# A change to a kernel

A Trainium2 kernel in raw Bass. Each change is traced through the code before it is run; then its result is given, and at the end why.

## The inputs

From the reference program:

~~~python
kernel_name = 'mk_cond_resid_d4_seqx_r4_9c0c0f'
~~~

The reference program's inputs, by name, type and shape:

~~~text
x: float32 [32, 64, 512]
itok_B_1_198: int32 [32]
itok_B_0_3: int32 [32]
itok_B_0_6: int32 [32]
itok_Bx257_0_4111: int32 [32, 257]
itok_B_37_3939: int32 [32]
L0_cond_weights: float32 [200, 64, 64]
L1_cond_W_base: float32 [512, 512]
L1_cond_Wt: float32 [512, 512]
L1_cond_A: float32 [4, 16, 512]
L1_cond_B_w: float32 [4, 512, 16]
L1_cond_Wp: float32 [512, 512]
L1_cond_scaling: float32 [4]
L2_cond_W: float32 [512, 512]
L2_cond_A: float32 [8, 16, 512]
L2_cond_Bm: float32 [8, 512, 16]
L2_cond_scalings: float32 [8]
L3_cond_Wq: float32 [512, 512]
L3_cond_Wk: float32 [256, 512]
L3_cond_Wv: float32 [256, 512]
L3_cond_Wo: float32 [512, 512]
L3_cond_q_norm_scale: float32 [64]
L3_cond_k_norm_scale: float32 [64]
L3_cond_k_blocks: float32 [4112, 4, 16, 64]
L3_cond_v_blocks: float32 [4112, 4, 16, 64]
~~~

## The kernel

This version passes the check below. Parts that the changes do not touch are left out, as marked.

~~~python
from contextlib import ExitStack
import numpy as np
import concourse.bass as bass
from concourse import mybir
F32 = mybir.dt.float32
F32R = mybir.dt.float32r
ARENA = 26880
I32 = mybir.dt.int32
U32 = mybir.dt.uint32
ALU = mybir.AluOpType
ACT = mybir.ActivationFunctionType
AX = mybir.AxisListType
NB, T, D, HD = 32, 64, 512, 64
NPAIR = 16
NG = 4
# ... lines 16 to 19 left out
RS, RP, RT, RW = 4, 4, 4, 4
# ... lines 21 to 25 left out
MAGIC = 12582912.0
TWO_PI = 2.0 * np.pi
C1 = 6.28125
C2 = float(np.float32(np.round((TWO_PI - C1) * 2.0 ** 20) / 2.0 ** 20))
C3 = float(np.float32(TWO_PI - C1 - C2))
# ... lines 31 to 36 left out
        at += w
    return at
NCF = _columns(CF, [("ident", 128), ("band", 320), ("iotac", 256), ("la", 160), ("lb", 160), ("iota16", 16),
                    ("eps", 1), ("inv", 32), ("t", 1), ("e", 1), ("e64", 1), ("m16", 1), ("val", 1), ("m16b", 1), ("valb", 1)])
NCI = _columns(CI, [("cond", 16), ("kvtok", 16), ("idx1", 32), ("idx2", 32), ("kvall", 32), ("kvw", 1),
                    ("c", 1), ("b257", 1)])
# ... lines 43 to 50 stand in the diff
            front += [(("win",), 6)]
        if G == 3:
            front += [(("winT",), 6)]
        front += [(("x3", G, o), o) for o in range(4)]
        if G == 1:
            front += [(("io",), 4), (("spA",), 6), (("spB",), 7), (("bw",), 5)]
        for p in range(4 * G, 4 * G + 4):
            front += [(("kv", p), 4 + p % 4)]
            if p == 5:
                front += [(("kill",), 3)]
# ... lines 61 to 64 left out
    turned = [("qt", 0), ("kt", 0, 0), ("kt", 0, 1)]
# ... lines 66 to 75 left out
    for key, bank in front:
        table[key] = (bank, times[bank])
        times[bank] += 1
    for banks, uses in (((0, 1), score), ((4, 5, 6, 7), turned), ((2,), outs), ((3,), wide)):
        for i, key in enumerate(uses):
            bank = banks[i % len(banks)]
            table[key] = (bank, times[bank])
            times[bank] += 1
    return table
SEMS = (
    "x1", "u1", "vt", "d12", "u12", "v12", "vu", "z1", "z2", "x3", "kv", "q", "qt", "io", "bw", "kill", "win", "winT",
# ... lines 87 to 94 stand in the diff
) + tuple(f"{k}{s}{h}{c}" for k in ("old", "patch") for s in range(RO) for h in range(2) for c in range(2))
def program(nc, X, W0, WB, WT, AT, BT, WP, W2, A2, V2D, WQKV, WO, KV, TBL, CFD, CID, FSD, SCR, SCRQ, out):
    ctx = ExitStack()
    with ctx:
        S = {name: ctx.enter_context(nc.semaphore("s_" + name)) for name in SEMS}
        def sb(name, shape, dt=F32):
# ... lines 101 to 103 left out
        def at_(*key):
            return psum[PS[key][0]]
        def bank(*key):
            return S[f"b{PS[key][0]}"]
        def out_of(*key):
            return S[f"b{PS[key][0]}"], PS[key][1] + 1
        cf = sb("cf", [128, NCF])
        ci = sb("ci", [128, NCI], I32)
        fs = sb("fs", [128, NFS])
        def c(name, p0=0, p1=128):
            a, b = CF[name]
            return cf[p0:p1, a:b]
        def cint(name, p0=0, p1=128):
            a, b = CI[name]
            return ci[p0:p1, a:b]
# ... lines 119 to 121 left out
        ident = c("ident")
        x3T = sb("x3T", [128, 4, 2048])
        sc = sb("sc", [128, 2, 512])
        tr_ = sb("tr_", [128, RW, 2, 2, 32])
# ... lines 126 to 131 left out
        sq = sb("sq", [128, 2, 512])
        yy = sb("yy", [128, 512])
        t1 = sb("t1", [128, 512])
        t2 = sb("t2", [128, 512])
        ss = sb("ss", [128, 2, 8])
        gg = sb("gg", [128, 4, 2, 32])
        nt = sb("nt", [128, 2, 512])
        nq = sb("nq", [128, 2, 512])
        thr = sb("thr", [128, 32])
        nmx = sb("nmx", [128, 128])
# ... lines 142 to 144 left out
        inw = sb("inw", [128, 16], U32)
# ... lines 146 to 154 left out
        d12 = halves("d12", 0, [128, 4, 512])
        x1 = halves("x1", 4096, [128, 4, 512])
        x3 = halves("x3", 8192, [128, 4, 512])
        wkv = halves("wkv", 12288, [128, 4, 512])
        u1 = halves("u1", 16384, [128, 4, 128])
        u12 = halves("u12", 17408, [128, 4, 128])
        v12 = halves("v12", 18432, [128, 512])
        vu = halves("vu", 19456, [128, 128])
        v2 = halves("v2", 19712, [128, 512])
        zs = place("zs", 20736, [128, 512], F32R)
        z2 = halves("z2", 21248, [128, 512])
# ... lines 166 to 180 left out
        rs = place("rs", 22144, [128, 2, 256])
# ... lines 182 to 184 left out
        xs = x3T[:, :, 1536:2048]
# ... lines 186 to 189 left out
        d1r = slot(1)
        d2r = slot(2)
        last = slot(3).rearrange("p a n -> p (a n)")
        w0 = last[:, 0:1024].rearrange("p (a b n) -> p a b n", a=2, b=4)
        u2r = last[:, 1024:1536].rearrange("p (k n) -> p k n", k=4)
# ... lines 195 to 199 left out
        E = tmp[0:32, 0:672].rearrange("p (i b) -> p i b", b=32)
# ... lines 201 to 206 left out
        idx = x3T[:, 3, 512:1024]
        rows = tmp[0:32, 1664:1920]
        win = tmq[0:32, 1344:1664]
        wine = tmq[0:32, 1664:1984]
# ... lines 211 to 229 left out
        PAIRS = range(NPAIR)
        KJ = [("k", p, 8 * (p // 4) + p % 4) for p in PAIRS]
        QJ = [("q", p, 8 * (p // 4) + p % 4 + 4) for p in PAIRS]
        ALL = slice(None)
        def part(t, *ix):
            return tuple(a[ix] for a in t)
        def twice(key):
            return at_(key)[:, 0:256].rearrange("p (a n) -> p a n", n=64).unsqueeze(2).to_broadcast([128, 4, 2, 64])
        @block.tensor
        def _(pe):
            mm, tr = nc.tensor.matmul, nc.tensor.transpose
# ... lines 241 to 249 left out
            def layer0(G):
                pe.wait_ge(S["x"], 16 * (G + 1))
                pe.wait_ge(S["w0"], G + 1)
                for fc in range(4):
# ... lines 254 to 257 left out
                    ins.then_inc(S["x1"])
            def factors():
# ... lines 260 to 266 left out
                ins.then_inc(S["u1"])
# ... lines 268 to 274 left out
                ins.then_inc(S["vt"])
            def products():
                pe.wait_ge(S["d1i"], 1)
                pe.wait_ge(S["d2i"], 1)
                pe.wait_ge(S["u2r"], 16)
                for i in range(4):
                    C = slice(i * 128, i * 128 + 128)
                    ps = empty("d12", i)
                    for j in range(4):
                        ins = mm(ps[:, :], d1r[:, j, C], d2r[:, j, :], start=(j == 0), stop=(j == 3))
                    ins.then_inc(S["d12"])
                    ps = empty("u12") if i == 0 else at_("u12")
# ... lines 287 to 292 stand in the diff
                    ins = mm(ps[:, :], v1T[:, j, :], d2r[:, j, :], start=(j == 0), stop=(j == 3))
                ins.then_inc(S["v12"])
                ps = empty("vu")
                for j in range(4):
                    ins = mm(ps[:, 0:128], v1T[:, j, :], u2r[:, j, :], start=(j == 0), stop=(j == 3))
                ins.then_inc(S["vu"])
            def ranks(G):
                ps = empty("z1", G)
                if G == 0:
                    pe.wait_ge(*out_of("u1"))
                for k in range(4):
                    pe.wait_ge(*out_of("x1", G, k))
                    ins = three(ps[:, :], part(u1, ALL, k, ALL), part(x1, ALL, k, ALL), k == 0, k == 3)
                ins.then_inc(S["z1"])
                ps = empty("z2", G)
                if G == 0:
# ... lines 309 to 314 stand in the diff
                mm(ps[:, :], vu[1][:, :], zs[:, :], start=False, stop=False)
                mm(ps[:, :], vu[0][:, :], zs[:, :], start=False, stop=True).then_inc(S["z2"])
            def dense(G, o):
# ... lines 318 to 327 stand in the diff
                C = slice(o * 128, o * 128 + 128)
                if o == 0:
                    if G == 0:
                        pe.wait_ge(S["v2c"], 1)
                    pe.wait_ge(S["z2c"], G + 1)
                three(at_("x3", G, o)[:, :], part(v2, ALL, C), part(z2, ALL, ALL), False, True).then_inc(S["x3"])
            def kv(p):
                G = p // 4
                C = slice((p % 4) * 128, (p % 4) * 128 + 128)
                ps = empty("kv", p)
                for k in range(4):
                    if p % 4 == 0:
                        pe.wait_ge(S["x3l"], 4 * G + k + 1)
                    ins = three(ps[:, :], part(x3, ALL, k, C), part(wkv, ALL, k, ALL), k == 0, k == 3)
                ins.then_inc(S["kv"])
            def q(p):
                C = slice((p % 4) * 128, (p % 4) * 128 + 128)
# ... lines 345 to 356 left out
            def index_old():
                pe.wait_ge(S["rows"], 1)
# ... lines 359 to 362 left out
            def index_spread():
                pe.wait_ge(S["E"], 1)
# ... lines 365 to 370 left out
                mm(ps[0:32, 8:9], E[:, 20, :], ones[:, 0:1], start=True, stop=True).then_inc(S["bw"])
            def index_kill():
                pe.wait_ge(S["cross"], 1)
# ... lines 374 to 378 left out
            def index_win():
                pe.wait_ge(S["alive"], 1)
# ... lines 381 to 384 left out
                ins.then_inc(S["win"])
            def index_winT():
                pe.wait_ge(S["wine"], 1)
                i32 = c("ident", 0, 32)[:, 0:32]
                ps = empty("winT")
# ... lines 390 to 399 stand in the diff
                    index_win()
                if G == 3:
# ... lines 402 to 411 stand in the diff
                    pe.wait_ge(S["wkv"], 1)
                if G == 1:
                    index_old()
                    index_spread()
                for p in range(4 * G, 4 * G + 4):
# ... lines 417 to 419 left out
                if G < NG - 1:
                    layer0(G + 1)
                if G == 0:
                    pe.wait_ge(S["wqc"], 1)
# ... lines 424 to 438 left out
            def scores(j):
                b, gp = j // 2, j % 2
                p, h = b // 2, b % 2
                if j % 4 == 0:
                    pe.wait_ge(*out_of("qt", p))
                pe.wait_ge(*out_of("kt", b, gp))
                ps = (empty("s", 2 * j), empty("s", 2 * j + 1))
                C = slice(gp * 256 + h * 128, gp * 256 + h * 128 + 128)
# ... lines 447 to 513 left out
        def _(act):
            copy = nc.scalar.copy
            def x1c(G):
                for fc in range(4):
                    act.wait_ge(S["x1"], 4 * G + fc + 1)
                    copy(x1[0][:, fc, :], at_("x1", G, fc)[:, :]).then_inc(S["x1h"])
            def square(kind, p, i):
                w = 256 if kind == "k" else 512
                act.wait_ge(S["kv" if kind == "k" else "q"], p + 1)
                if i >= 2:
                    act.wait_ge(S["ssum"], i - 1)
                nc.scalar.square(sq[:, i % 2, 0:w], at_("kv" if kind == "k" else "q", p)[:, 0:w]).then_inc(S["sq"])
            def root(kind, p, i):
                act.wait_ge(S["ssum"], i + 1)
                r = ss[:, i % 2, 0:4 if kind == "k" else 8]
                nc.scalar.activation(r, r, ACT.Sqrt, bias=c("eps")).then_inc(S["root"])
            def new_v(p):
                act.wait_ge(S["ky"], p + 1)
# ... lines 532 to 545 stand in the diff
            act.wait_ge(S["wqr"], 16)
            for k in range(4):
                copy(wq[0][:, k, :], wqr[:, k, :]).then_inc(S["wqh"])
            act.wait_ge(S["ang"], 1)
            nc.scalar.activation(sc[:, 0, :], sq[:, 0, :], ACT.Sin)
            nc.scalar.activation(sc[:, 1, :], yy[:, :], ACT.Sin).then_inc(S["sincos"])
            act.wait_ge(S["sincos"], 1)
            def split_wo(i):
                act.wait_ge(S["wor"], 16 * (i + 1))
                copy(wo[0][:, 2 * i, :], wor[:, 0, :])
                copy(wo[0][:, 2 * i + 1, :], wor[:, 1, :]).then_inc(S["woh"])
            for G in range(NG):
                for o in range(4):
                    act.wait_ge(S["x3"], 4 * G + o + 1)
                    copy(x3[0][:, o, :], at_("x3", G, o)[:, :])
                    copy(x3T[:, o, G * 512:(G + 1) * 512], at_("x3", G, o)[:, :]).then_inc(bank("x3", G, o))
# ... lines 562 to 576 left out
            def qtc(p):
# ... lines 578 to 580 left out
                copy(qT[:, p % RQ, :], at_("qt", p)[:, :]).then_inc(bank("qt", p))
            def kth(b, gp):
# ... lines 583 to 586 left out
                first, last = ((0, 384), (384, 640))[h]
                copy(ks[:, p % 2, gp, first:last], at_("kt", b, gp)[:, 0:last - first]).then_inc(bank("kt", b, gp))
            def turned_p(m):
# ... lines 590 to 593 left out
                copy(PT[:, m % RT, :], at_("pt", m)[:, 0:384]).then_inc(bank("pt", m))
            def exponent(n):
                act.wait_ge(*out_of("s", n))
                if n == 0:
                    act.wait_ge(S["pzero"], 1)
# ... lines 599 to 602 left out
            def sums_o(b):
                act.wait_ge(S["rt"], b + 1)
                copy(rT[:, b % 2, :], at_("o", b)[:, 256:512]).then_inc(S["rtc"])
            def high_o(b):
                act.wait_ge(*out_of("o", b))
# ... lines 608 to 614 left out
            for j in range(NSTEP + 1):
# ... lines 616 to 619 left out
                if j >= LO and j % 2 == 0 and (j - LO) // 2 < NB:
                    high_o((j - LO) // 2)
                for g2 in range(2):
                    if j < NJ:
                        exponent(2 * j + g2)
                    if j % 2 == 0 and j // 2 + 1 < NB:
# ... lines 626 to 632 stand in the diff
                    act.wait_ge(S["f"], p + 1)
                    if p >= 2:
                        act.wait_ge(S[f"out{p % 2}"], 16 * (p // 2))
                    copy(Fo[:, p % 2, :], at_("f", p)[:, :]).then_inc(bank("f", p))
        @block.vector
        def _(dve):
# ... lines 639 to 646 left out
            def lag(ins):
                n = mark(ins)
                yield
                dve.wait_ge(S["vstep"], n)
            def go(chain, n):
                for _ in range(n):
                    next(chain, None)
            dve.wait_ge(S["ci"], 16)
            mark(v.tensor_scalar(w0i[:, :], cint("cond"), 64, None, ALU.mult))
            step(v.tensor_scalar(ti[:, 0:1], cint("kvw"), 4, None, ALU.arith_shift_right))
            mark(v.tensor_scalar(ti[:, 1:2], cint("kvw"), 15, None, ALU.bitwise_and))
            v.tensor_tensor(w0i[:, :], w0i[:, :], cint("c").to_broadcast([128, 16]), ALU.add).then_inc(S["w0i"])
            v.tensor_tensor(ti[:, 2:3], ti[:, 0:1], cint("b257"), ALU.add).then_inc(S["ti"])
# ... lines 660 to 665 stand in the diff
            mark(v.tensor_scalar(mk1[:, :], cint("idx1"), c("e64"), None, ALU.is_equal))
            mark(v.tensor_scalar(mk2[:, :], cint("idx2"), c("e"), None, ALU.is_equal))
            step(v.tensor_scalar(thr[:, :], cint("kvall"), -256.0, BIGC, ALU.add, ALU.mult))
            def blockdiag(G):
                dve.wait_ge(S[f"stage{G}"], 64)
                if G >= 2:
                    dve.wait_ge(S["x1"], 4 * (G - 2) + 4)
                for h in range(2):
                    a = slice(h * 64, h * 64 + 64)
                    idb = c("ident", h * 64, h * 64 + 64)[:, a]
                    ins = v.tensor_tensor(w0[a, G % 2, :, a], stage(G)[a, :, :],
                                          idb.unsqueeze(1).to_broadcast([64, 4, 64]), ALU.add)
                ins.then_inc(S["w0"])
            blockdiag(0)
            def low_half(t, ix, src):
                return v.tensor_tensor(t[1][ix], src, t[0][ix], ALU.subtract)
            def x1l(G):
# ... lines 683 to 708 stand in the diff
            dve.wait_ge(S["vt"], 1)
            v.tensor_copy(v1T[:, :, :].rearrange("p a (b n) -> p a b n", b=2), twice("vt")).then_inc(bank("vt"))
            dve.wait_ge(S["v2r"], 16)
            step(v.tensor_scalar(v2r, v2r, f("s2"), None, ALU.mult))
            step(v.tensor_copy(v2[0][:, :], v2r))
            v.tensor_tensor(v2[1][:, :], v2r, v2[0][:, :], ALU.subtract).then_inc(S["v2c"])
            def scaled_halves(key, cols, t, sem):
                dve.wait_ge(S[key], 1)
                v.tensor_scalar(t1[:, 0:cols], at_(key)[:, 0:cols], f("s1"), None, ALU.mult).then_inc(bank(key))
                dve.wait_ge(*out_of(key))
                step(v.tensor_copy(t[0][:, :], t1[:, 0:cols]))
                v.tensor_tensor(t[1][:, :], t1[:, 0:cols], t[0][:, :], ALU.subtract).then_inc(S[sem])
                dve.wait_ge(S[sem], 1)
            def cache_rows():
# ... lines 723 to 727 left out
                v.tensor_tensor(E, blkf.unsqueeze(2).to_broadcast([32, 21, 32]),
                                c("ident", 0, 32)[:, 0:32].unsqueeze(1).to_broadcast([32, 21, 32]), ALU.mult).then_inc(S["E"])
# ... lines 730 to 732 left out
                v.tensor_copy(kvf, rf).then_inc(S["rows"])
# ... lines 734 to 740 left out
            def match():
                dve.wait_ge(S["bw"], 1)
                v.tensor_copy(bwA, at_("bw")[:, 0:1])
                v.tensor_copy(bwB, at_("bw")[0:32, 8:9]).then_inc(bank("bw"))
                dve.wait_ge(*out_of("bw"))
                a, b_ = at_("spA"), at_("spB")
                v.tensor_scalar(MA[:, 0:320], a[:, 0:320], bwA, None, ALU.is_equal)
                v.tensor_scalar(MB[:, 0:320], a[0:32, 0:320], bwB, None, ALU.is_equal).then_inc(bank("spA"))
                v.tensor_scalar(MA[:, 320:672], b_[:, 0:352], bwA, None, ALU.is_equal)
                v.tensor_scalar(MB[:, 320:672], b_[0:32, 0:352], bwB, None, ALU.is_equal).then_inc(S["spread"])
                v.scalar_tensor_tensor(CA, b_[:, 192:352], bwA, c("la"), ALU.is_equal, ALU.mult).then_inc(S["spread"])
                v.scalar_tensor_tensor(CB, b_[0:32, 192:352], bwB, c("lb", 0, 32), ALU.is_equal, ALU.mult).then_inc(bank("spB"))
                dve.wait_ge(*out_of("spB"))
                v.tensor_copy(kvf, rf).then_inc(S["cross"])
            def survive():
                dve.wait_ge(S["kill"], 1)
                ps = at_("kill")
                step(v.tensor_scalar(tA, ps[:, 0:16], 0.0, None, ALU.is_equal))
                v.tensor_scalar(tB, ps[0:32, 16:32], 0.0, None, ALU.is_equal).then_inc(bank("kill"))
                dve.wait_ge(*out_of("kill"))
                mark(v.tensor_tensor(tA, tA, vA, ALU.mult))
                step(v.tensor_tensor(tB, tB, vB, ALU.mult))
                v.tensor_tensor(VA, tA, gA, ALU.mult)
                v.tensor_tensor(VB[:, :], tB, gB, ALU.mult).then_inc(S["alive"])
            def winners():
# ... lines 766 to 771 left out
                v.scalar_tensor_tensor(wine, win, -1.0, wine, ALU.add, ALU.add).then_inc(S["wine"])
            def indices():
                dve.wait_ge(S["winT"], 1)
# ... lines 775 to 777 left out
                v.tensor_copy(inw[0:64, :], pr[:, 0, :]).then_inc(S["inw"])
                v.tensor_copy(inw[64:128, :], pr[:, 1, :]).then_inc(bank("winT"))
            def masked_rank(s, G, mk):
                dve.wait_ge(S[s], G + 1)
                v.tensor_tensor(t1[:, :].rearrange("p (b t) -> p b t", b=8),
                                at_(s, G)[:, :].rearrange("p (b t) -> p b t", b=8),
                                mk[:, 8 * G:8 * G + 8].unsqueeze(2).to_broadcast([128, 8, 64]), ALU.mult).then_inc(bank(s, G))
                dve.wait_ge(*out_of(s, G))
            def z1c(G):
                masked_rank("z1", G, mk1)
                step(v.tensor_copy(zs[:, :], t1[:, :]))
                v.tensor_tensor(zs[64:128, :], t1[64:128, :], zs[64:128, :], ALU.subtract).then_inc(S["z1c"])
            def z2c(G):
                masked_rank("z2", G, mk2)
                step(v.tensor_copy(z2[0][:, :], t1[:, :]))
                v.tensor_tensor(z2[1][:, :], t1[:, :], z2[0][:, :], ALU.subtract).then_inc(S["z2c"])
# ... lines 794 to 797 left out
            def reduce(kind, p, i):
                nh = 4 if kind == "k" else 8
                dve.wait_ge(S["sq"], i + 1)
                v.tensor_reduce(ss[:, i % 2, 0:nh], sq[:, i % 2, 0:64 * nh].rearrange("p (h d) -> p h d", d=64), AX.X,
                                ALU.add).then_inc(S["ssum"])
            def scale(kind, p, i):
                nh = 4 if kind == "k" else 8
                r = ss[:, i % 2, 0:nh]
                dve.wait_ge(S["root"], i + 1)
                step(v.reciprocal(r, r))
                if kind == "k":
                    scaled(4, at_("kv", p), r).then_inc(S["ky"])
                    dve.wait_ge(S["ky"], p + 1)
# ... lines 811 to 816 stand in the diff
                tb = tr_[:, i % RW, :, :, :]
                y = yy[:, 0:w].rearrange("p (h a d) -> p h a d", a=2, d=32)
                dve.wait_ge(S["tr"], i + 1)
                v.tensor_tensor(t1[:, 0:w].rearrange("p (h a d) -> p h a d", a=2, d=32), y,
                                tb[:, 0, :, :].unsqueeze(1).to_broadcast([128, nh, 2, 32]), ALU.mult)
                t2v = t2[:, 0:w].rearrange("p (h a d) -> p h a d", a=2, d=32)
                v.tensor_tensor(t2v[:, :, 0, :], y[:, :, 1, :], tb[:, 1, 0, :].unsqueeze(1).to_broadcast([128, nh, 32]),
# ... lines 824 to 868 stand in the diff
            blockdiag(1)
            z2c(0)
            lows("wkvh", wkv, wkr).then_inc(S["wkv"])
            lows("wqh", wq, wqr).then_inc(S["wqc"])
            for G in range(NG):
                if G == 0:
                    chain = cache_rows()
                if G == 1:
                    chain = writers()
                if G == 2:
                    dve.wait_ge(S["win"], 1)
                    v.tensor_copy(w336, at_("win")[0:32, 0:336]).then_inc(bank("win"))
                    dve.wait_ge(*out_of("win"))
                    chain = winners()
                if G == 3:
                    indices()
                go(chain, 99)
                if G == 1:
                    dve.wait_ge(S["io"], 1)
                    v.tensor_copy(io[:, :, :].rearrange("p a b -> p (a b)"), at_("io")[:, 0:64]).then_inc(bank("io"))
                    match()
                reduce(*KJ[4 * G])
                for p in range(4 * G, 4 * G + 4):
                    if p % 4 < 3:
# ... lines 893 to 900 stand in the diff
                    blockdiag(2)
# ... lines 902 to 914 stand in the diff
            def lows_wo(i):
                dve.wait_ge(S["woh"], i + 1)
                v.tensor_tensor(wo[1][:, 2 * i, :], wor[:, 0, :], wo[0][:, 2 * i, :], ALU.subtract)
                v.tensor_tensor(wo[1][:, 2 * i + 1, :], wor[:, 1, :], wo[0][:, 2 * i + 1, :], ALU.subtract).then_inc(S["wo"])
            masked = {}
            def maskb(b):
                at = 64 * (b % 2)
# ... lines 922 to 928 stand in the diff
                if late:
                    dve.wait_ge(S["pv"], 2 * b + 2)
                    dve.wait_ge(S["rtc"], b + 1)
                    if b >= 2:
                        dve.wait_ge(S["oth"], b - 1)
                    v.tensor_tensor(On[:, b % 2, :], at_("o", b)[:, 0:256], rT[:, b % 2, :], ALU.mult).then_inc(bank("o", b))
                if 0 <= j - LV < NJ:
# ... lines 936 to 939 left out
                    v.tensor_copy(PT[:, m % RT, :], at_("pt", m)[:, 0:384]).then_inc(bank("pt", m))
                if j < NJ:
                    if j == 0:
                        dve.wait_ge(S["mask0"], 1)
                    if j % 2 == 0:
                        dve.wait_ge(S["vstep"], masked[j // 2])
                    for n in (2 * j, 2 * j + 1):
                        dve.wait_ge(S["s"], n + 1)
                        if n >= RS:
# ... lines 949 to 956 stand in the diff
                    a = j // 2 - 1
                    dve.wait_ge(S["exp"], 4 * a + 4)
                    v.reciprocal(rs[:, a % 2, :].rearrange("p (g d) -> p g d", g=4),
                                 sm[:, 4 * a:4 * a + 4].unsqueeze(2).to_broadcast([128, 4, 64])).then_inc(S["rs"])
                if late:
                    dve.wait_ge(S["oth"], b + 1)
                    v.tensor_tensor(oTd[1][:, b // 2 % 2, :, :, b % 2 * 64:b % 2 * 64 + 64],
                                    On[:, b % 2, :].rearrange("p (g h t) -> p g h t", g=2, h=2),
                                    oTd[0][:, b // 2 % 2, :, :, b % 2 * 64:b % 2 * 64 + 64], ALU.subtract).then_inc(S["otl"])
        @block.gpsimd
        def _(pool):
            g = nc.gpsimd
            off = bass.IndirectOffsetOnAxis
# ... lines 970 to 978 stand in the diff
                ins.then_inc(S["tr"])
            pool.wait_ge(S["w0i"], 1)
            for G in range(4):
                for p in range(4 * G, 4 * G + 4):
                    g.indirect_dma_start(stage(G)[:, p % 4, :], None, W0[:, :],
                                         off(ap=w0i[:, p:p + 1].bitcast(U32), axis=0)).then_inc(S[f"stage{G}"], 16)
                if G == 0:
                    pool.wait_ge(S["ti"], 1)
                    g.indirect_dma_start(blk[:, :], None, TBL[:, :],
                                         off(ap=ti[0:32, 2:3].bitcast(U32), axis=0)).then_inc(S["blk"], 16)
            def old(p):
                if p >= RO:
                    pool.wait_ge(S["pv"], 4 * (p - RO) + 4)
                for h in range(2):
                    for c_ in range(2):
                        b = 2 * p + h
                        g.indirect_dma_start(KVo[:, p % RO, h * 2 + c_, :], None, KV[:, :],
# ... lines 996 to 1017 stand in the diff
            for p in PAIRS:
                if p >= RO:
                    old(p)
                g.indirect_dma_start(KVn[:, p % 4, :], None, SCR[:, :],
                                     off(ap=inw[:, p:p + 1], axis=0)).then_inc(S[f"new{p % 4}"], 16)
                for h in range(2):
                    for c_ in range(2):
                        b = 2 * p + h
                        pool.wait_ge(S[f"old{p % RO}{h}{c_}"], 16 * (p // RO + 1))
# ... lines 1027 to 1029 left out
                if p == 0:
# ... lines 1031 to 1033 left out
                        ins = g.memset(Pp[:, r, 384:448], 0.0)
                    ins.then_inc(S["pzero"])
                    g.tensor_copy(mask[:, 0, 256:320], c("band")[:, 256:320])
                    g.tensor_copy(mask[:, 1, 0:64], c("band")[:, 256:320]).then_inc(S["mask0"])
        @block.sync
        def _(sp):
# ... lines 1040 to 1056 stand in the diff
            d(wqr, WQKV[:, :, 0:512]).then_inc(S["wqr"], 16)
            for G in range(NG):
                if G + 1 < NG:
                    sp.wait_ge(S["x1"], 4 * G + 4)
                    d(xs, X[:, G + 1, :, :]).then_inc(S["x"], 16)
                if G == 3:
                    sp.wait_ge(S["x3"], 16)
                    d(wor[:, :, :], WO[:, 0:2, :]).then_inc(S["wor"], 16)
                    for p in range(2):
                        sp.wait_ge(S[f"nq{p}"], 16)
                        d(ql[:, p, :], SCRQ[p * 128:(p + 1) * 128, :]).then_inc(S[f"ql{p}"], 16)
                for p in range(4 * G, 4 * G + 4):
                    sp.wait_ge(S["kr"], p + 1)
                    sp.wait_ge(*out_of("kv", p))
                    d(SCR[p * 128:(p + 1) * 128, :], nt[:, p % 2, :]).then_inc(S[f"n{p % 2}"], 16)
                for p in range(4 * G, 4 * G + 4):
                    sp.wait_ge(S["qr"], p + 1)
                    d(SCRQ[p * 128:(p + 1) * 128, :], nq[:, p % 2, :]).then_inc(S[f"nq{p % 2}"], 16)
            def load_q(p):
                if p >= 2:
                    sp.wait_ge(S["qt"], p - 1)
                sp.wait_ge(S[f"nq{p % 2}"], 16 * (p // 2 + 1))
                d(ql[:, p % 2, :], SCRQ[p * 128:(p + 1) * 128, :]).then_inc(S[f"ql{p % 2}"], 16)
            sp.wait_ge(S["wo"], 1)
# ... lines 1081 to 1083 left out
            for p in PAIRS:
                sp.wait_ge(*out_of("f", p))
# ... lines 1086 to 1088 left out
            sp.wait_ge(S["out0"], 16 * 8)
            sp.wait_ge(S["out1"], 16 * 8)
def _constants():
    cf = np.zeros((128, NCF), np.float32)
# ... lines 1093 to 1120 left out
def _layout(i):
    a = {k: np.asarray(v) for k, v in i.items()}
    cf, cc = _constants()
# ... lines 1124 to 1129 left out
        return np.repeat(v.reshape(16, 2).T, 64, axis=0)
# ... lines 1131 to 1143 left out
    def rows(w):
# ... lines 1145 to 1190 left out
~~~

## The check

Each version is built for the chip and then run in the instruction-level simulator with its race detector on. The run must end, and the outputs must be finite and agree with the reference within bounds. A version can fail by a data race, a semaphore race, a deadlock, NaN or inf, wrong values, a read of memory that it has not written, or a refusal by the build. The simulator fills memory that was never written with NaN and refuses most reads of bytes that still belong to an earlier tile.

## Change 1, to the kernel above

~~~diff
--- before.py
+++ after.py
@@ -43,8 +43,8 @@
 FS = {}
 NFS = _columns(FS, [("qs", 64), ("ks", 64), ("s1", 1), ("s2", 1)])
 def _banks():
-    front = [(("x1", 0, fc), fc) for fc in range(4)] + [(("u1",), 4), (("vt",), 5)]
-    front += [(("d12", 0), 6), (("u12",), 4), (("d12", 1), 7), (("d12", 2), 2), (("d12", 3), 3), (("v12",), 5), (("vu",), 0)]
+    front = [(("d12", 0), 4), (("u12",), 3), (("d12", 1), 5), (("d12", 2), 6), (("d12", 3), 7)]
+    front += [(("x1", 0, fc), fc) for fc in range(4)] + [(("u1",), 4), (("vt",), 5), (("v12",), 6), (("vu",), 7)]
     for G in range(NG):
         front += [(("z1", G), 4), (("z2", G), 5)]
         if G == 2:
@@ -87,8 +87,8 @@
     "kt", "s", "pt", "pv", "rt", "f",
     "x1h", "u1h", "d12h", "u12h", "wkvh", "wqh", "sincos", "sq", "root", "woh", "exp", "rtc", "oth",
     "vstep", "w0i", "ti", "ones", "w0", "d1i", "d2i", "v12c", "vuc", "wkv", "wqc", "wo", "v2c", "z1c", "z2c",
-    "E", "rows", "cross", "alive", "spread", "wine", "inw", "ang", "ssum", "ky", "turned", "kr", "qr", "rs", "otl",
-    "tr", "x3l", "pzero", "mask0",
+    "E", "rows", "cross", "alive", "spread", "wine", "inw", "ang", "ssum", "ky", "turned", "straight", "kr", "qr", "rs", "otl",
+    "tr", "x3l", "crossed", "pzero", "mask0",
     "b0", "b1", "b2", "b3", "b4", "b5", "b6", "b7",
     "ci", "cf", "fs", "x", "stage0", "stage1", "stage2", "stage3", "blk", "wt", "at", "wp", "bt", "wb", "u2r", "v2r",
     "w2", "wqr", "wkr", "wor", "n0", "n1", "nq0", "nq1", "ql0", "ql1", "out0", "out1", "new0", "new1", "new2", "new3",
@@ -287,6 +287,7 @@
                     for j in range(4):
                         ins = mm(ps[:, C], d1r[:, j, C], u2r[:, j, :], start=(j == 0), stop=(j == 3))
                 ins.then_inc(S["u12"])
+            def products_low():
                 pe.wait_ge(*out_of("vt"))
                 ps = empty("v12")
                 for j in range(4):
@@ -309,6 +310,8 @@
                     pe.wait_ge(*out_of("u12"))
                 for k in range(4):
                     three(ps[:, :], part(u12, ALL, k, ALL), part(x1, ALL, k, ALL), k == 0, False)
+            def ranks_low(G):
+                ps = at_("z2", G)
                 if G == 0:
                     pe.wait_ge(S["vuc"], 1)
                 pe.wait_ge(S["z1c"], G + 1)
@@ -318,10 +321,14 @@
                 C = slice(o * 128, o * 128 + 128)
                 if G == 0 and o == 0:
                     pe.wait_ge(*out_of("d12", 3))
-                    pe.wait_ge(S["v12c"], 1)
                 ps = empty("x3", G, o)
                 for k in range(4):
                     three(ps[:, :], part(d12, ALL, k, C), part(x1, ALL, k, ALL), k == 0, False)
+            def first(G, o):
+                C = slice(o * 128, o * 128 + 128)
+                ps = at_("x3", G, o)
+                if G == 0 and o == 0:
+                    pe.wait_ge(S["v12c"], 1)
                 mm(ps[:, :], v12[1][:, C], zs[:, :], start=False, stop=False)
                 mm(ps[:, :], v12[0][:, C], zs[:, :], start=False, stop=False)
             def second(G, o):
@@ -390,10 +397,10 @@
                 for j in range(2):
                     tr(ps[:, j * 32:(j + 1) * 32], wine[:, j * 128:(j + 1) * 128], i32)
                 tr(ps[0:64, 64:96], wine[:, 256:320], i32).then_inc(S["winT"])
-            pe.wait_ge(S["cf"], 16)
+            products()
             layer0(0)
             factors()
-            products()
+            products_low()
             for G in range(NG):
                 ranks(G)
                 if G == 2:
@@ -402,10 +409,15 @@
                     index_winT()
                 dense(G, 0)
                 dense(G, 1)
+                ranks_low(G)
+                first(G, 0)
+                first(G, 1)
+                dense(G, 2)
+                first(G, 2)
                 second(G, 0)
-                dense(G, 2)
                 second(G, 1)
                 dense(G, 3)
+                first(G, 3)
                 second(G, 2)
                 second(G, 3)
                 if G == 0:
@@ -532,14 +544,14 @@
                 if p >= 2:
                     act.wait_ge(S[f"n{p % 2}"], 16 * (p // 2))
                 copy(nt[:, p % 2, 256:512], at_("kv", p)[:, 256:512]).then_inc(bank("kv", p))
-            x1c(0)
-            act.wait_ge(S["u1"], 1)
-            copy(u1[0][:, :, :].rearrange("p a (b n) -> p a b n", b=2), twice("u1")).then_inc(S["u1h"])
             for i in range(4):
                 act.wait_ge(S["d12"], i + 1)
                 copy(d12[0][:, i, :], at_("d12", i)[:, :]).then_inc(S["d12h"])
             act.wait_ge(S["u12"], 1)
             copy(u12[0][:, :, :].rearrange("p a b -> p (a b)"), at_("u12")[:, :]).then_inc(S["u12h"])
+            x1c(0)
+            act.wait_ge(S["u1"], 1)
+            copy(u1[0][:, :, :].rearrange("p a (b n) -> p a b n", b=2), twice("u1")).then_inc(S["u1h"])
             act.wait_ge(S["wkr"], 16)
             for k in range(4):
                 copy(wkv[0][:, k, :], wkr[:, k, :]).then_inc(S["wkvh"])
@@ -626,7 +638,7 @@
                         kth(j // 2 + 1, g2)
                 if j % 4 == 1 and j // 4 + 1 < NPAIR:
                     qtc(j // 4 + 1)
-                if j == 1:
+                if j == 2:
                     split_wo(1)
                 p, k = divmod(j - LF, 4)
                 if 0 <= p < NPAIR and k == 3:
@@ -660,6 +672,15 @@
             step(v.memset(w0[:, :, :, :], 0.0))
             v.memset(ones[:, :], 1.0).then_inc(S["ones"])
             dve.wait_ge(S["cf"], 16)
+            def with_identity(raw):
+                for k in range(4):
+                    o = raw[:, k, k * 128:(k + 1) * 128]
+                    ins = v.tensor_tensor(o, o, ident, ALU.add)
+                return ins
+            dve.wait_ge(S["wb"], 16)
+            with_identity(d1r).then_inc(S["d1i"])
+            dve.wait_ge(S["w2"], 16)
+            with_identity(d2r).then_inc(S["d2i"])
             dve.wait_ge(S["fs"], 16)
             step(v.tensor_copy(rf, ti[:, 1:2]))
             step(v.tensor_scalar(oh, c("iota16", 0, 32), rf[0:32, :], None, ALU.is_equal))
@@ -683,26 +704,47 @@
                 for fc in range(4):
                     dve.wait_ge(S["x1h"], 4 * G + fc + 1)
                     low_half(x1, (ALL, fc, ALL), at_("x1", G, fc)[:, :]).then_inc(bank("x1", G, fc))
-            def with_identity(raw):
-                for k in range(4):
-                    o = raw[:, k, k * 128:(k + 1) * 128]
-                    ins = v.tensor_tensor(o, o, ident, ALU.add)
-                return ins
             def lows(high, t, raw):
                 for k in range(4):
                     dve.wait_ge(S[high], k + 1)
                     ins = v.tensor_tensor(t[1][:, k, :], raw[:, k, :], t[0][:, k, :], ALU.subtract)
                 return ins
-            x1l(0)
             for n, nm in enumerate(("qs", "ks")):
                 s2 = f(nm).rearrange("p (a b) -> p a b", a=2)
                 v.tensor_scalar(gg[:, 2 * n, :, :], s2, 1.0, 8.0, ALU.add, ALU.mult)
                 v.tensor_scalar(gg[:, 2 * n + 1, 0, :], s2[:, 1, :], 1.0, -8.0, ALU.add, ALU.mult)
                 mark(v.tensor_scalar(gg[:, 2 * n + 1, 1, :], s2[:, 0, :], 1.0, 8.0, ALU.add, ALU.mult))
-            dve.wait_ge(S["wb"], 16)
-            with_identity(d1r).then_inc(S["d1i"])
-            dve.wait_ge(S["w2"], 16)
-            with_identity(d2r).then_inc(S["d2i"])
+            def angles():
+                ang = t1[:, :].rearrange("p (a d) -> p a d", a=16)
+                kvg = t2[:, 0:16]
+                yield from lag(v.tensor_copy(kvg, cint("kvtok")))
+                yield from lag(v.tensor_scalar(kvg, kvg, c("t"), None, ALU.add))
+                yield from lag(v.tensor_tensor(ang, kvg.unsqueeze(2).to_broadcast([128, 16, 32]),
+                                               c("inv").unsqueeze(1).to_broadcast([128, 16, 32]), ALU.mult))
+                A = t1[:, :]
+                n_, m_ = idx[:, :], t2[:, :]
+                for dst, off in ((sq[:, 0, :], 0.0), (yy[:, :], 0.25)):
+                    yield from lag(v.tensor_scalar(n_, A, float(1.0 / TWO_PI), off, ALU.mult, ALU.add))
+                    yield from lag(v.tensor_scalar(m_, n_, MAGIC, None, ALU.add))
+                    yield from lag(v.tensor_scalar(n_, m_, -MAGIC, None, ALU.add))
+                    yield from lag(v.scalar_tensor_tensor(dst, n_, -C1, A, ALU.mult, ALU.add))
+                    yield from lag(v.scalar_tensor_tensor(m_, n_, -C2, dst, ALU.mult, ALU.add))
+                    yield from lag(v.scalar_tensor_tensor(dst, n_, -C3, m_, ALU.mult, ALU.add))
+                    if off:
+                        yield from lag(v.tensor_scalar(dst, dst, float(np.pi / 2), None, ALU.add))
+                    yield from lag(v.tensor_scalar(dst, dst, 3.1415925, -3.1415925, ALU.min, ALU.max))
+                v.tensor_copy(nmx[:, 0:1], dst[:, 0:1]).then_inc(S["ang"])
+                dve.wait_ge(S["ang"], 1)
+            chain = angles()
+            for i in range(4):
+                dve.wait_ge(S["d12h"], i + 1)
+                low_half(d12, (ALL, i, ALL), at_("d12", i)[:, :]).then_inc(bank("d12", i))
+                go(chain, 5)
+            go(chain, 99)
+            dve.wait_ge(S["u12h"], 1)
+            v.tensor_tensor(u12[1][:, :, :].rearrange("p a b -> p (a b)"), at_("u12")[:, :],
+                            u12[0][:, :, :].rearrange("p a b -> p (a b)"), ALU.subtract).then_inc(bank("u12"))
+            x1l(0)
             dve.wait_ge(S["u1h"], 1)
             u = [t[:, :, :].rearrange("p a (b n) -> p a b n", b=2) for t in u1]
             v.tensor_tensor(u[1], twice("u1"), u[0], ALU.subtract).then_inc(bank("u1"))
@@ -811,6 +853,17 @@
                 else:
                     scaled(8, at_("q", p), r).then_inc(bank("q", p))
                     dve.wait_ge(*out_of("q", p))
+            def rotate_q(kind, p, i):
+                dve.wait_ge(S["tr"], i + 1)
+                v.tensor_tensor(t1[:, :].rearrange("p (h a d) -> p h a d", a=2, d=32),
+                                yy[:, :].rearrange("p (h a d) -> p h a d", a=2, d=32),
+                                tr_[:, i % RW, 0, :, :].unsqueeze(1).to_broadcast([128, 8, 2, 32]), ALU.mult).then_inc(S["straight"])
+            def add_q(p):
+                dve.wait_ge(S["straight"], p + 1)
+                dve.wait_ge(S["crossed"], p + 1)
+                if p >= 2:
+                    dve.wait_ge(S[f"nq{p % 2}"], 16 * (p // 2))
+                v.tensor_tensor(nq[:, p % 2, :], t1[:, :], t2[:, :], ALU.add).then_inc(S["qr"])
             def rotate(kind, p, i):
                 nh = 4 if kind == "k" else 8
                 w = nh * 64
@@ -824,45 +877,10 @@
                                 ALU.mult)
                 v.tensor_tensor(t2v[:, :, 1, :], y[:, :, 0, :], tb[:, 1, 1, :].unsqueeze(1).to_broadcast([128, nh, 32]),
                                 ALU.mult).then_inc(S["turned"])
-                dve.wait_ge(S["turned"], i + 1)
-                if kind == "k":
-                    if p >= 2:
-                        dve.wait_ge(S[f"n{p % 2}"], 16 * (p // 2))
-                    v.tensor_tensor(nt[:, p % 2, 0:256], t1[:, 0:256], t2[:, 0:256], ALU.add).then_inc(S["kr"])
-                else:
-                    if p >= 2:
-                        dve.wait_ge(S[f"nq{p % 2}"], 16 * (p // 2))
-                    v.tensor_tensor(nq[:, p % 2, :], t1[:, :], t2[:, :], ALU.add).then_inc(S["qr"])
-            def angles():
-                ang = t1[:, :].rearrange("p (a d) -> p a d", a=16)
-                kvg = t2[:, 0:16]
-                yield from lag(v.tensor_copy(kvg, cint("kvtok")))
-                yield from lag(v.tensor_scalar(kvg, kvg, c("t"), None, ALU.add))
-                yield from lag(v.tensor_tensor(ang, kvg.unsqueeze(2).to_broadcast([128, 16, 32]),
-                                               c("inv").unsqueeze(1).to_broadcast([128, 16, 32]), ALU.mult))
-                A = t1[:, :]
-                n_, m_ = idx[:, :], t2[:, :]
-                for dst, off in ((sq[:, 0, :], 0.0), (yy[:, :], 0.25)):
-                    yield from lag(v.tensor_scalar(n_, A, float(1.0 / TWO_PI), off, ALU.mult, ALU.add))
-                    yield from lag(v.tensor_scalar(m_, n_, MAGIC, None, ALU.add))
-                    yield from lag(v.tensor_scalar(n_, m_, -MAGIC, None, ALU.add))
-                    yield from lag(v.scalar_tensor_tensor(dst, n_, -C1, A, ALU.mult, ALU.add))
-                    yield from lag(v.scalar_tensor_tensor(m_, n_, -C2, dst, ALU.mult, ALU.add))
-                    yield from lag(v.scalar_tensor_tensor(dst, n_, -C3, m_, ALU.mult, ALU.add))
-                    if off:
-                        yield from lag(v.tensor_scalar(dst, dst, float(np.pi / 2), None, ALU.add))
-                    yield from lag(v.tensor_scalar(dst, dst, 3.1415925, -3.1415925, ALU.min, ALU.max))
-                v.tensor_copy(nmx[:, 0:1], dst[:, 0:1]).then_inc(S["ang"])
-                dve.wait_ge(S["ang"], 1)
-            chain = angles()
-            for i in range(4):
-                dve.wait_ge(S["d12h"], i + 1)
-                low_half(d12, (ALL, i, ALL), at_("d12", i)[:, :]).then_inc(bank("d12", i))
-                go(chain, 5)
-            go(chain, 99)
-            dve.wait_ge(S["u12h"], 1)
-            v.tensor_tensor(u12[1][:, :, :].rearrange("p a b -> p (a b)"), at_("u12")[:, :],
-                            u12[0][:, :, :].rearrange("p a b -> p (a b)"), ALU.subtract).then_inc(bank("u12"))
+                dve.wait_ge(S["turned"], p + 1)
+                if p >= 2:
+                    dve.wait_ge(S[f"n{p % 2}"], 16 * (p // 2))
+                v.tensor_tensor(nt[:, p % 2, 0:256], t1[:, 0:256], t2[:, 0:256], ALU.add).then_inc(S["kr"])
             scaled_halves("v12", 512, v12, "v12c")
             scaled_halves("vu", 128, vu, "vuc")
             z1c(0)
@@ -893,8 +911,8 @@
                         reduce(*KJ[p + 1])
                     scale(*KJ[p])
                     rotate(*KJ[p])
-                if G == 1:
-                    survive()
+                    if p == 6:
+                        survive()
                 if G < NG - 1:
                     x1l(G + 1)
                 if G == 0:
@@ -902,13 +920,14 @@
                     blockdiag(3)
                 reduce(*QJ[4 * G])
                 for p in range(4 * G, 4 * G + 4):
-                    if p % 4 < 3:
-                        reduce(*QJ[p + 1])
-                    elif G < NG - 1:
+                    if p % 4 == 3 and G < NG - 1:
                         dve.wait_ge(S["qr"], p)
                         z1c(G + 1)
                     scale(*QJ[p])
-                    rotate(*QJ[p])
+                    rotate_q(*QJ[p])
+                    if p % 4 < 3:
+                        reduce(*QJ[p + 1])
+                    add_q(p)
                 if G < NG - 1:
                     dve.wait_ge(S["qr"], 4 * G + 4)
                     z2c(G + 1)
@@ -922,7 +941,6 @@
                 masked[b] = mark(v.scalar_tensor_tensor(mask[:, b % 2, at:at + 256], c("iotac"), thr[:, b:b + 1],
                                                         c("band")[:, 0:256], ALU.add, ALU.min))
             maskb(0)
-            lows_wo(0)
             for j in range(NSTEP + 1):
                 b = (j - LO) // 2
                 late = j >= LO and j % 2 == 0 and b < NB
@@ -949,8 +967,8 @@
                             dve.wait_ge(S["exp"], n - RS + 1)
                         v.tensor_tensor_reduce(Sp[:, n % RS, :], at_("s", n)[:, 0:320], mask[:, j // 2 % 2, :],
                                                -0.0625, 3.0e38, ALU.add, ALU.min, nmx[:, n:n + 1]).then_inc(bank("s", n))
-                if j == 1:
-                    lows_wo(1)
+                if j in (0, 3):
+                    lows_wo(j // 3)
                 if j % 2 == 0 and j // 2 + 1 < NB:
                     maskb(j // 2 + 1)
                 if j % 2 == 0 and 0 <= j // 2 - 1 < NB:
@@ -970,9 +988,21 @@
             def low_x3(G, o):
                 pool.wait_ge(*out_of("x3", G, o))
                 g.tensor_tensor(x3[1][:, o, :], x3T[:, o, G * 512:(G + 1) * 512], x3[0][:, o, :], ALU.subtract).then_inc(S["x3l"])
+            def crossed(kind, p, i):
+                y = yy[:, :].rearrange("p (h a d) -> p h a d", a=2, d=32)
+                o = t2[:, :].rearrange("p (h a d) -> p h a d", a=2, d=32)
+                tb = tr_[:, i % RW, 1, :, :]
+                pool.wait_ge(S["tr"], i + 1)
+                pool.wait_ge(*out_of("q", p))
+                g.tensor_tensor(o[:, :, 0, :], y[:, :, 1, :], tb[:, 0, :].unsqueeze(1).to_broadcast([128, 8, 32]), ALU.mult)
+                g.tensor_tensor(o[:, :, 1, :], y[:, :, 0, :], tb[:, 1, :].unsqueeze(1).to_broadcast([128, 8, 32]),
+                                ALU.mult).then_inc(S["crossed"])
             def turns(kind, p, i):
-                if i >= RW:
-                    pool.wait_ge(S["turned"], i - RW + 1)
+                if kind == "q":
+                    pool.wait_ge(S["turned"], p + 1)
+                elif p >= 4:
+                    pool.wait_ge(S["straight"], p - 3)
+                    pool.wait_ge(S["crossed"], p - 3)
                 for a in range(2):
                     ins = g.tensor_tensor(tr_[:, i % RW, a, :, :], sc[:, 1 - a, 32 * p:32 * p + 32].unsqueeze(1).to_broadcast([128, 2, 32]),
                                           gg[:, (0 if kind == "q" else 2) + a, :, :], ALU.mult)
@@ -996,22 +1026,26 @@
                                              off(ap=io[:, c_, b:b + 1], axis=0)).then_inc(S[f"old{p % RO}{h}{c_}"], 16)
             pool.wait_ge(S["sincos"], 1)
             for G in range(NG):
+                if G == 3:
+                    pool.wait_ge(S["winT"], 1)
+                    pool.wait_ge(S["wqc"], 1)
+                    old(1)
+                    old(2)
                 for o in range(4):
                     low_x3(G, o)
-                if G == 3:
-                    pool.wait_ge(S["x1"], 16)
-                    pool.wait_ge(S["v2c"], 1)
-                    pool.wait_ge(S["wqc"], 1)
                 for i in range(4):
                     turns(*KJ[4 * G + i])
-                for i in range(4):
-                    if G == 3 and i > 0:
-                        old(i)
-                    turns(*QJ[4 * G + i])
                 if G == 1:
                     pool.wait_ge(*out_of("io"))
                     pool.wait_ge(S["wkv"], 1)
                     old(0)
+                if G == 2:
+                    pool.wait_ge(S["x1"], 16)
+                    pool.wait_ge(S["v2c"], 1)
+                    old(3)
+                for i in range(4):
+                    turns(*QJ[4 * G + i])
+                    crossed(*QJ[4 * G + i])
             pool.wait_ge(*out_of("winT"))
             pool.wait_ge(S["n0"], 16 * 8)
             pool.wait_ge(S["n1"], 16 * 8)
@@ -1040,17 +1074,16 @@
             d = nc.sync.dma_start
             d(ci[:, :], CID[:, :]).then_inc(S["ci"], 16)
             d(cf[:, :], CFD[:, :]).then_inc(S["cf"], 16)
+            d(d1r, WB[:, :, :]).then_inc(S["wb"], 16)
+            d(d2r, W2[:, :, :]).then_inc(S["w2"], 16)
+            d(u2r, A2[:, :, :]).then_inc(S["u2r"], 16)
+            d(xs, X[:, 0, :, :]).then_inc(S["x"], 16)
             d(fs[:, :], FSD[:, :]).then_inc(S["fs"], 16)
-            d(xs, X[:, 0, :, :]).then_inc(S["x"], 16)
-            sp.wait_ge(S["stage0"], 64)
             d(wt, WT[:, :, :]).then_inc(S["wt"], 16)
             d(at[:, :, :], AT[:, :, :]).then_inc(S["at"], 16)
             d(wp, WP[:, :, :]).then_inc(S["wp"], 16)
             d(bt[:, :, :], BT[:, :, :]).then_inc(S["bt"], 16)
-            d(d1r, WB[:, :, :]).then_inc(S["wb"], 16)
-            d(u2r, A2[:, :, :]).then_inc(S["u2r"], 16)
             d(v2r, V2D[:, :]).then_inc(S["v2r"], 16)
-            d(d2r, W2[:, :, :]).then_inc(S["w2"], 16)
             sp.wait_ge(S["vt"], 1)
             d(wkr, WQKV[:, :, 512:1024]).then_inc(S["wkr"], 16)
             sp.wait_ge(S["vu"], 1)
~~~

### Trace

1. Hunks in order.
- `_banks`: d12 now in 4,5,6,7, u12 in 3, all before x1 (0..3); u1 in 4, vt in 5, v12 in 6, vu in 7.
- `SEMS`: adds `straight`, `crossed`.
- PE: `products` split, `products_low` added; `ranks`/`ranks_low` and `dense`/`first` split; the `cf` wait removed; the products run first; new order per G.
- ACT: d12 and u12 copies before `x1c(0)`; `split_wo(1)` at j 2.
- DVE: identity adds, `angles` and the d12/u12 lows move ahead of `x1l(0)`.
- DVE: `rotate_q` and `add_q` replace rotate for q; `turned` counts k only; `survive` at p 6; reduce(q) later; `lows_wo` at j 0 and 3.
- Pool: `crossed` writes t2; `turns` waits change; `old(1..3)` move.
- SP: DMA order changes; the `stage0` wait is removed.

2. Is bank order the same in the table and on PE? Bank 3: u12 (0), x1(0,3) (1). Bank 4: d12_0 (0), u1 (1), z1_0 (2). Bank 5: d12_1, vt, z2_0. Bank 6: d12_2, v12. Bank 7: d12_3, vu. PE issues products, layer0, factors, products_low, ranks, which is the same order in every bank. `empty("u12")` comes once, at i 0, and each d12 has a bank of its own, so the interleaved u12 groups meet no other group's start.

3. Does the start-up stall? PE needs `d1i`, `d2i`, `u2r`. DVE gives the first two after cf, wb and w2, none of which needs PE. ACT copies d12, giving `d12h`. DVE passes `blockdiag(0)` (gathers issued by Pool after `w0i`), then reads each d12 and releases 4..7. It then takes u12 low, b3=1, and x1(0,3) may start. ACT `x1c(0)`, DVE `x1l(0)`, u1, vt (b5=2), `v12` (needs b6≥1, true), `vu` follow. No circle appears.

4. PE lost `pe.wait_ge(S["cf"], 16)`. `d1i` is incremented after `dve.wait_ge(S["cf"], 16)`, so every later PE read of ident is ordered through it. ACT's eps is reached through `d12` in the same way.

5. `ranks(0)` waits `out_of("u1")` = b4≥2, `out_of("x1",0,k)` and `out_of("u12")` = b3≥1. `dense(0,0)` waits `out_of("d12",3)` = b7≥1; the other d12 lows were issued before it on DVE, a strict FIFO. `ranks_low` waits `vuc` and `z1c` before reading vu and zs; `first(0,0)` waits `v12c`, and zs is already covered. The stop flags: z2 ends in `stop=True`, x3 ends in `second`. The open groups sit in 0..3 and 5, all different banks, so no `first_mm` clears another's bits.

6. Can zs be overwritten early? `z1c(G+1)` waits z1≥G+2, incremented by a PE matmul behind `first(G,3)`; the Trainium skill's TensorE page says matmuls complete in program order. z2 is held likewise by the z2 count of the next group.

7. Could the dense blocks placed before `ranks_low(G+1)` wedge DVE? DVE's `z1c(G+1)` before scale of the last q needs only `ranks(G+1)`'s z1, which precedes them. `z2c(G+1)` comes after all four `add_q`, so any q bank is released by then.

8. The q rotation for p=0, i=4: scale writes yy and increments the q bank; Pool's `crossed` waits `tr`≥5 and `out_of("q", 0)`, then reads yy and writes t2. DVE writes t1, `straight`=1. `add_q(0)` waits straight≥1 and crossed≥1. At p=1 the next yy write follows `add_q(0)` on DVE, hence Pool's reads are over; Pool's next t2 write waits for the q bank increment issued after `add_q(0)`. At p=3, `z1c` uses t1 after `qr`≥3. At p=4, K rotate writes t2 behind `add_q(3)`, which held crossed≥4. At p=15 both counts reach 16. The pool operands are fp32 in SBUF, which is legal.

9. tr_ slots: K p=4 has i=8, slot 0, last used by q p=0; waits `straight`≥1 and `crossed`≥1, which match. Q p=5 has i=13, slot 1, last used by K p=5: `turned`≥6, matching the p+1 count. Q p=15 waits 16. `crossed` reads tr_ on Pool after its own `tr` wait, so the Q7 core order is not relied on.

10. Later reduce: ACT square(i) waits ssum≥i-1 and root(i) waits ssum≥i+1. With scale(i) before reduce(i+1), root(i) has reduce(i) already; square(i+1) needs only reduce(i-1). A root placed behind square(i+1) is still reachable. ACT's exact order is left out.

11. Pool waits: at G=1 `io` needs PE's `index_old`, before kv, and DVE's copy before any q; satisfied without q rotation. At G=2 `x1`≥16 needs layer0(3), which follows kv of G=2; those need from Pool only work already issued, of this group `low_x3`. X[3] is loaded once x1≥12 and q of G=1 has been stored. `blockdiag(3)` sits in an earlier group. At G=3 `winT` needs `wine`, made at G=2, and PE issues it ahead of dense(3,0). No deadlock.

12. What may `old(1..3)` overwrite? If slots are the KVo slots, slot 3 holds w0 (x1≥16), u2r (vu done) and v2r (`v2c`). Slots 1 and 2 hold d1r and d2r, later wqr (`wqc`) and plausibly tmp/tmq; their last printed reader is the transpose of `wine`, covered by `winT`. `indices` copies `pr` and releases the winT bank, so pr looks like PSUM. The slot definition and lines 775-777 are left out.

13. Survive at p 6: `kill` has its place in the front list after kv(5), and `cross` comes from `match`. The call stands after rotate(6), so PE can have issued the kill matmul. The kill call line is left out.

14. Angles now write t1, t2, sq, yy and `idx` = x3T[:,3,512:1024] before factors has read wt, at, wp, bt. Formerly `d12h` implied that factors was over. Would one of those alias x3T there? Their definitions are left out; nothing printed shows an overlap. This remains the main unclosed place. xs is at 1536:2048, disjoint.

15. SP: wt lost its `stage0` wait. Gather completion never protected the blockdiag read, so it paced only. wkr still waits `vt`, wqr `vu`; PE issues both after the d1r and d2r reads.

16. wo: `lows_wo(0)` at j 0 gives `wo`=1, SP loads the second pair, ACT splits it at j 2, DVE takes lows at j 3. ACT at j 2 needs from DVE only work ahead of its lows at j 3, and wor's reload still waits on `wo`. DVE j 0 needs nothing SP loads after `wo`.

17. Weighing: no printed line gives a failure. The riskiest new access is Pool's `crossed` on yy and t2, closed by `dve.wait_ge(S["crossed"], p + 1)` and `pool.wait_ge(*out_of("q", p))`. What could still fail is a race from the unseen aliases of steps 12 and 14. The forecast is a pass.

Verdict before the run: it passes the check (chance of passing: 75 in 100).

### Result

The version passed the check. It also gave the right result on a Trainium2 chip.

## Why change 1 passed

A near version failed with a data race:

~~~text
RaceCondition: Single-core race (core 0)
READ(tr_) without proper synchronization with prior op WRITE(tr_) which is Pool instruction #36, but this READ is only synchronized with Pool instructions through #34.
Prior Instruction I-6564 :  PL TensorTensor out=[dt.float32@tr__set+64:[[512, 128], [1, 64]]] in=[dt.float32@sc_set:[[1024, 128], [0, 2], [1, 32]], dt.float32@gg_set+64:[[256, 128], [1, 64]]] op=AluOpType.mult  update:S[s_tr]++1
Current Instruction I-6566 :  PL TensorTensor wait:S[s_b4]>=5 out=[dt.float32@t2_set:[[512, 128], [64, 8], [1, 32]]] in=[dt.float32@yy_set+32:[[512, 128], [64, 8], [1, 32]], dt.float32@tr__set+64:[[512, 128], [0, 8], [1, 32]]] op=AluOpType.mult 
~~~

From that version to this one:

~~~diff
--- before.py
+++ after.py
@@ -993,4 +993,5 @@
                 o = t2[:, :].rearrange("p (h a d) -> p h a d", a=2, d=32)
                 tb = tr_[:, i % RW, 1, :, :]
+                pool.wait_ge(S["tr"], i + 1)
                 pool.wait_ge(*out_of("q", p))
                 g.tensor_tensor(o[:, :, 0, :], y[:, :, 1, :], tb[:, 0, :].unsqueeze(1).to_broadcast([128, 8, 32]), ALU.mult)
~~~

The likely weak point is the new Pool routine `crossed`. For q at p=0 the loop runs `turns(*QJ[4 * G + i])` and then `crossed(*QJ[4 * G + i])`. `turns` writes the sine half of `tr_` slot 0 (i=4) and increments `tr`. `crossed` reads that half at once on the same engine. Here `pool.wait_ge(S["tr"], i + 1)` holds the read until `tr` is 5.

The near version lacks only that line. I-6564 writes `tr__set+64` with `update:S[s_tr]++1`. I-6566 reads the first 32 of those 64 elements with only `wait:S[s_b4]>=5`. That wait is `out_of("q", 0)`: bank 4 holds d12 0, u1, z1, kv 0 and q 0. DVE increments it from `scale`, before `rotate_q` waits on `tr`, so it does not cover Pool's #36; the checker saw synchronization only through #34.

The deciding rule comes from the message: issue order on Pool does not order a read behind a write. The Trainium skill's GPSIMD page states the hazard for partitions that a different core wrote. Both operands span 128 partitions from the same start, so each core rereads its own share. The checker is stricter here, and harm on a chip from the near version is not run.

The trace in hindsight. The forecast was right. Step 9 decided it: it names the `tr` wait ahead of the read that the near version lost. Step 8 closes `yy` and `t2`, and its counts recompute. Step 17 ranks that pair as riskiest, while the near failure was on `tr_`. Step 15 is false in "PE issues both after the d1r and d2r reads". `vt` comes from `factors`, before `products_low`, whose v12 matmuls still read `d2r`; only `vu` follows them. Where `wkr` lies is left out. Steps 12, 13 and 14 rested on left-out lines, and step 10 on an unseen ACT order. The pass settles these for the checker, and the chip run gave the right result.

To carry over. When a rotation step moves to Pool and reads a table that Pool wrote just before, check for a wait on that write's own semaphore; a wait on another engine's count that does not depend on the write leaves it open to the checker.
